# A change to a kernel

A Trainium2 kernel in Tile. Each change is traced through the code before it is run; then its result is given, and at the end why.

## The inputs

The reference program's inputs, by name, type and shape:

~~~text
x: float32 [16, 1024, 256]
adj: int32 [1024, 1024]
L0_gnn_mlp1_w: float32 [256, 512]
L0_gnn_mlp1_b: float32 [512]
L0_gnn_mlp2_w: float32 [512, 256]
L0_gnn_mlp2_b: float32 [256]
L0_gnn_W_fc: float32 [512, 512]
L0_gnn_a_fc: float32 [1024, 1]
L0_gnn_W_hand: float32 [256, 256]
L0_gnn_a_hand: float32 [512, 1]
L1_gnn_W: float32 [256, 256]
L1_gnn_a: float32 [512, 1]
~~~

## The kernel

This version passes the check below. Parts that the changes do not touch are left out, as marked.

~~~python
from contextlib import ExitStack
import concourse.bass as bass
import concourse.tile as tile
from concourse import mybir
from concourse._compat import with_exitstack
from concourse.masks import make_identity
F32 = mybir.dt.float32
BF16 = mybir.dt.bfloat16
I32 = mybir.dt.int32
U8 = mybir.dt.uint8
AF = mybir.ActivationFunctionType
OP = mybir.AluOpType
AX = mybir.AxisListType
PSUM = bass.MemoryType.PSUM
P = 128
HALF = 512
BIG = 1.0e30
EPS = 1e-5
SLOPE_A = 0.2
SLOPE_B = 0.01
from functools import partial
# ... lines 22 to 25 left out
def fast_path(ctx: ExitStack, tc: tile.TileContext, alarm, x, adj, w1, b1, w2, b2, w_fc, a_fc,
              w_hand, a_hand, w_l1, a_l1, out):
    nc = tc.nc
    NB, N, F = x.shape
    H = w1.shape[1]
    NT = N // P
    FC = F // P
    HC = H // P
    NH = N // HALF
    TH = HALF // P
    R = H + 2
    K = H + 1
    const = ctx.enter_context(tc.tile_pool(name="const", bufs=1))
    big = ctx.enter_context(tc.tile_pool(name="big", bufs=1))
    work = ctx.enter_context(tc.tile_pool(name="work", bufs=2))
    small = ctx.enter_context(tc.tile_pool(name="small", bufs=3))
    psum = ctx.enter_context(tc.tile_pool(name="psum", bufs=1, space=PSUM))
    dram = ctx.enter_context(tc.tile_pool(name="dram", bufs=1, space=bass.MemoryType.DRAM))
    def mm_psum(name):
        return psum.tile([P, HALF], F32, tag="mm", name=name, bufs=4)
# ... lines 46 to 49 left out
    def load_x(b, name):
        xt = big.tile([P, NT, F], F32, tag="x", name=f"{name}_{b}", bufs=2)
        nc.sync.dma_start(xt, x[b].rearrange("(t p) f -> p t f", p=P))
        return xt
# ... lines 54 to 64 left out
    nc.gpsimd.affine_select(out=upto, in_=upto, pattern=[[1, P]], compare_op=OP.is_ge, fill=0.0,
                            base=0, channel_multiplier=-1)
    after = const.tile([P, P], F32, name="after")
# ... lines 68 to 70 left out
    b1_sb = const.tile([P, HC], F32, name="b1_sb")
# ... lines 72 to 76 left out
    def attention_weight(src, vec, kc, fo, parts, name):
        per = fo // parts
        extra = 2 // parts
        lo = 0 if parts == 2 else extra
        t = const.tile([P, kc, parts, per + extra], F32, name=name)
        for g in range(parts):
            nc.sync.dma_start(
                t[:, :, g, lo:lo + per],
                src[:, g * per:(g + 1) * per].rearrange("(c p) f -> p c f", p=P))
        a_bc = big.tile([P, 2, fo], F32, tag="seq", name=name + "_a", bufs=2)
        nc.sync.dma_start(a_bc.rearrange("p s f -> p (s f)"), broadcast_rows(vec, 2 * fo))
        for s in range(2):
            col = t[:, :, s, per] if parts == 2 else t[:, :, 0, s]
            for c in range(kc):
                acc = small.tile([P, 2], F32, tag="wacc", name="wacc")
                for g in range(parts):
                    junk = work.tile([P, HALF], F32, tag="e1", name="wjunk")
                    nc.vector.scalar_tensor_tensor(
                        junk[:, :per], t[:, c, g, lo:lo + per], 1.0,
                        a_bc[:, s, g * per:(g + 1) * per], op0=OP.mult, op1=OP.mult,
                        accum_out=acc[:, g:g + 1])
                if parts == 2:
                    nc.vector.tensor_add(col[:, c:c + 1], acc[:, 0:1], acc[:, 1:2])
                else:
                    nc.vector.tensor_copy(col[:, c:c + 1], acc[:, 0:1])
        return t
    wfc_sb = attention_weight(w_fc, a_fc, HC, H, 2, "wfc_sb")
    w2_sb = const.tile([P, HC, F], F32, name="w2_sb")
# ... lines 105 to 111 stand in the diff
    nc.vector.memset(zero, 0.0)
    for k in range(2):
        for s in range(2):
            nc.sync.dma_start(fine_d[k][N:N + 1, s * K:(s + 1) * K], zero)
            nc.sync.dma_start(coarse_d[k][s * P:s * P + 1, s * K:(s + 1) * K], zero)
    edge = const.tile([P, NT, N], U8, name="edge")
    trouble = const.tile([P, 2], F32, name="trouble")
    nc.vector.memset(trouble, 0.0)
    def build_masks(t):
        valid = work.tile([P, N], BF16, tag="e1", name="valid")
        low = small.tile([P, NH + 1], F32, tag="low", name="low")
        for h in range(NH):
            a_t = work.tile([P, HALF], I32, tag="e2", name="adj_t")
            nc.sync.dma_start(a_t, adj[t * P:(t + 1) * P, h * HALF:(h + 1) * HALF])
            nc.vector.tensor_scalar(valid[:, h * HALF:(h + 1) * HALF], a_t, 0.0, None, op0=OP.is_gt)
            nc.vector.tensor_reduce(low[:, h:h + 1], a_t, AX.X, OP.min)
        nc.vector.tensor_reduce(low[:, NH:], valid, AX.X, OP.max)
        nc.vector.tensor_scalar(low[:, NH:], low[:, NH:], 0.5, None, op0=OP.subtract)
        none = small.tile([P, 1], F32, tag="none", name="none")
        nc.vector.tensor_scalar(none, low[:, NH:], 0.0, None, op0=OP.is_lt)
        nc.vector.tensor_scalar(valid, valid, none, None, op0=OP.max)
        bad = small.tile([P, NH + 1], F32, tag="bad", name="bad")
        nc.vector.tensor_scalar(bad, low, 0.0, None, op0=OP.is_lt)
        for h in range(NH + 1):
            nc.vector.tensor_max(trouble[:, 0:1], trouble[:, 0:1], bad[:, h:h + 1])
        pt = psum.tile([P, NT, P], BF16, tag="tr", name="mask_ps", bufs=2)
        for j in range(NT):
# ... lines 139 to 147 stand in the diff
    def row_broadcast(dst, col):
        for u in range(len(col)):
            nc.tensor.transpose(dst[:, u * P:(u + 1) * P], col[u].to_broadcast([P, P]), ident)
    class Norm:
        def __init__(self, get_x, b, which):
            self.get_x, self.name = get_x, f"{which}_{b}"
            self.mv = self.hT = None
        def stats(self, t):
            if self.mv is None:
                self.mv = small.tile([P, NT, nc.vector.BN_AGGR_DIM], F32, tag="mv",
                                     name=f"mv{self.name}")
                self.rstd = small.tile([P, NT], F32, tag="rstd", name=f"rstd{self.name}")
            st = small.tile([P, nc.vector.BN_STATS_DIM], F32, tag="stats", name="stats")
            nc.vector.bn_stats(st, self.get_x()[:, t, :])
            nc.vector.bn_aggr(self.mv[:, t, :], st)
        def root(self, h):
            r = self.rstd[:, h * TH:(h + 1) * TH]
            nc.gpsimd.tensor_scalar_add(r, self.mv[:, h * TH:(h + 1) * TH, 1], EPS)
            nc.gpsimd.tensor_tensor(r, r, power[:, :TH], OP.pow)
        def turn(self, t):
            h, u = divmod(t, TH)
            if self.hT is None:
                self.hT = big.tile([P, FC, N], F32, tag="hT", name=f"hT{self.name}", bufs=2)
# ... lines 171 to 178 left out
            if u == TH - 1:
# ... lines 180 to 182 left out
        def stats_steps(self, h):
            return [partial(self.stats, t) for t in half(h)] + [partial(self.root, h)]
        def turn_steps(self, h):
            return [partial(self.turn, t) for t in half(h)]
    def half(h):
        return range(h * TH, (h + 1) * TH)
    class Masked:
        def __init__(self, get_hT, w_sb, slope, b, which):
            self.get_hT, self.w_sb, self.slope, self.name = get_hT, w_sb, slope, f"{which}_{b}"
            self.hm = None
            self.att = {}
            self.out = {}
        def project(self, t):
            if self.hm is None:
                self.hm = big.tile([P, NT, 2 + F + 1], F32, tag="hm", name=f"hm{self.name}",
                                   bufs=1)
                nc.gpsimd.memset(self.hm[:, :, 2 + F:], 1.0)
            ps = mm_psum(f"p{self.name}_{t}")
# ... lines 201 to 210 left out
        def vectors(self):
            slope = self.slope
            f1, f2 = self.hm[:, :, 0], self.hm[:, :, 1]
            ext_ps = tr_psum(f"extps{self.name}")
            row_broadcast(ext_ps[:, :2 * P], cols(self.ext))
            top = small.tile([P, 4], F32, tag="top", name=f"top{self.name}")
            nc.vector.tensor_reduce(top[:, 0:1], ext_ps[:, :P], AX.X, OP.max)
            nc.vector.tensor_reduce(top[:, 1:2], ext_ps[:, P:2 * P], AX.X, OP.min)
            g = small.tile([P, NT], F32, tag="g", name=f"g{self.name}")
            nc.vector.tensor_scalar(g, f1, top[:, 0:1], 0.0, op0=OP.add, op1=OP.max)
            nc.vector.tensor_scalar(top[:, 2:3], top[:, 0:1], slope - 1.0, None, op0=OP.mult)
            nc.vector.tensor_scalar(top[:, 3:4], top[:, 0:1], -slope, None, op0=OP.mult)
            nc.vector.scalar_tensor_tensor(trouble[:, 1:2], top[:, 0:1], top[:, 1:2],
                                           trouble[:, 1:2], op0=OP.subtract, op1=OP.max)
            self.qwd = qwd = small.tile([P, 3, NT], F32, tag="qwd", name=f"qwd{self.name}")
            nc.scalar.activation(qwd[:, 0, :], g, AF.Exp, scale=slope - 1.0)
            nc.scalar.activation(qwd[:, 1, :], f2, AF.Exp, bias=top[:, 2:3], scale=1.0 - slope)
            nc.scalar.activation(qwd[:, 2, :], f2, AF.Exp, bias=top[:, 3:4], scale=slope)
            nc.vector.tensor_scalar_max(qwd[:, 1, :], qwd[:, 1, :], W_MIN)
            nc.vector.tensor_scalar_max(qwd[:, 2, :], qwd[:, 2, :], D_MIN)
        def row(self):
            rows_ps = bc_psum(f"rowsps{self.name}")
            row_broadcast(rows_ps, cols(self.qwd[:, 0, :]))
            self.rows = work.tile([P, N], F32, tag="rows", name=f"rows{self.name}")
            nc.scalar.copy(self.rows, rows_ps)
# ... lines 236 to 253 stand in the diff
            ps, name = self.out[t], f"{self.name}_{t}"
            rec = small.tile([P, 1], F32, tag="rec1", name=f"rec{name}")
            nc.vector.reciprocal(rec, ps[:, F:F + 1])
            e = self.e = work.tile([P, F], F32, tag="e2", name=f"e{name}")
            nc.vector.tensor_scalar(e, ps[:, :F], rec, 0.0, op0=OP.mult, op1=OP.min)
            pos = work.tile([P, F], F32, tag="e1", name=f"pos{name}")
            nc.scalar.activation(pos, ps[:, :F], AF.Relu, scale=rec)
            nc.scalar.activation(e, e, AF.Exp)
            nc.scalar.activation(e, e, AF.Exp, bias=neg1)
            nc.gpsimd.tensor_add(pos, pos, o_nat[:, t, :])
            nc.gpsimd.tensor_add(e, e, pos)
            self.out[t] = e
        def update(self, t, xt):
            nc.vector.scalar_tensor_tensor(xt[:, t, :], self.out[t], 0.0, xt[:, t, :], op0=OP.max,
                                           op1=OP.add)
    class Gnn1(Masked):
        def finish(self, t, xt, b):
            ps = self.out[t]
            rec = small.tile([P, 1], F32, tag="rec1", name=f"rec{self.name}_{t}")
# ... lines 273 to 279 stand in the diff
    class Dense:
        def __init__(self, b):
# ... lines 282 to 287 stand in the diff
                self.resT = big.tile([P, HC, N], F32, tag="resT", name=f"resT_{self.b}", bufs=2)
            ps = mm_psum(f"m1_{self.b}_{h}_{c}")
            for kc in range(FC):
                nc.tensor.matmul(ps, lhsT=w1_sb[:, kc, c * P:(c + 1) * P],
                                 rhs=hT[:, kc, h * HALF:(h + 1) * HALF],
                                 start=(kc == 0), stop=(kc == FC - 1))
            nc.scalar.activation(self.resT[:, c, h * HALF:(h + 1) * HALF], ps, AF.Relu,
                                 bias=b1_sb[:, c:c + 1])
        def project(self, t, g):
            if self.h_nat is None:
                self.h_nat = big.tile([P, NT, 2, F + 1], F32, tag="seq", name=f"hnat_{self.b}",
                                      bufs=2)
                self.fs = small.tile([P, 2, NT], F32, tag="fs", name=f"fs_{self.b}")
            ps = mm_psum(f"h_{self.b}_{t}_{g}")
            for kc in range(HC):
                nc.tensor.matmul(ps[:, :F + 1], lhsT=self.resT[:, kc, t * P:(t + 1) * P],
                                 rhs=wfc_sb[:, kc, g, :], start=(kc == 0), stop=(kc == HC - 1))
            nc.scalar.copy(self.h_nat[:, t, g, :], ps[:, :F + 1])
            if g == 0:
                nc.gpsimd.tensor_copy(self.fs[:, 0, t:t + 1], self.h_nat[:, t, 0, F:])
                nc.gpsimd.memset(self.h_nat[:, t, 0, F:], 1.0)
        def row(self):
            b = self.b
# ... lines 311 to 315 left out
            self.r2 = work.tile([P, N], F32, tag="rows", name=f"r2_{b}")
            nc.scalar.copy(self.r2, r2_ps)
            ext_ps = tr_psum(f"extdps_{b}")
            row_broadcast(ext_ps[:, :P], [ext])
            self.top = small.tile([P, 3], F32, tag="topd", name=f"topd_{b}")
            nc.vector.tensor_reduce(self.top[:, 0:1], ext_ps[:, :P], AX.X, OP.max)
            nc.vector.tensor_scalar(self.top[:, 1:2], self.top[:, 0:1], -1.0, None, op0=OP.mult)
            nc.vector.tensor_scalar(self.top[:, 2:3], self.top[:, 0:1], -SLOPE_A, None,
                                    op0=OP.mult)
            self.ranks = small.tile([P, 3, NT], F32, tag="rank", name=f"rank_{b}")
            nc.gpsimd.memset(self.ranks[:, 0, :], 0.0)
            self.place = small.tile([P, NT], I32, tag="place", name=f"place_{b}")
        def rank(self, t):
            r2, rank = self.r2, self.ranks
            s = self.fs[:, 1, t:t + 1]
            junk = work.tile([P, N], U8, tag="junk", name=f"junk_{self.b}_{t}", bufs=1)
            if t:
                nc.vector.tensor_scalar(junk[:, :t * P], r2[:, :t * P], s, None, op0=OP.is_le,
                                        op1=OP.add, accum_out=rank[:, 0, t:t + 1])
            nc.vector.tensor_scalar(junk[:, t * P:], r2[:, t * P:], s, None, op0=OP.is_lt,
                                    op1=OP.add, accum_out=rank[:, 1, t:t + 1])
            nc.vector.scalar_tensor_tensor(junk[:, t * P:(t + 1) * P], r2[:, t * P:(t + 1) * P], s,
                                           after, op0=OP.is_equal, op1=OP.mult,
                                           accum_out=rank[:, 2, t:t + 1])
            nc.vector.scalar_tensor_tensor(self.place[:, t:t + 1], rank[:, 0, t:t + 1],
                                           rank[:, 1, t:t + 1], rank[:, 2, t:t + 1], op0=OP.add,
# ... lines 342 to 351 stand in the diff
            nc.vector.tensor_scalar(self.q, f1, self.top[:, 0:1], 0.0, op0=OP.add, op1=OP.max)
            nc.scalar.activation(self.q, self.q, AF.Exp, scale=SLOPE_A - 1.0)
            self.signs = small.tile([P, NT], F32, tag="signs", name=f"signs_{self.b}")
        def sign(self, t):
            junk = work.tile([P, N], mybir.dt.int8, tag="junk2", name=f"junk2_{self.b}_{t}",
                             bufs=1)
            nc.scalar.activation(junk, self.r2, AF.Sign, bias=self.fs[:, 0, t:t + 1],
                                 accum_out=self.signs[:, t:t + 1])
        def count(self):
            self.k = k = small.tile([P, 2, NT], I32, tag="k", name=f"k_{self.b}")
            nc.vector.tensor_scalar(k[:, 0, :], self.signs, -0.5, N / 2, op0=OP.mult, op1=OP.add)
# ... lines 363 to 369 stand in the diff
            nc.scalar.activation(self.bd[:, 0, :], xs[:, :, K], AF.Exp, bias=self.top[:, 1:2],
                                 scale=1.0)
            nc.scalar.activation(self.bd[:, 1, :], xs[:, :, K], AF.Exp, bias=self.top[:, 2:3],
                                 scale=SLOPE_A)
            self.tt = big.tile([P, NT, K], F32, tag="seq", name=f"tt_{b}", bufs=2)
            self.all_t = work.tile([P, K], F32, tag="all", name=f"all_{b}", bufs=1)
            nc.gpsimd.memset(self.tt[:, 0, :], 0.0)
        def sum_before(self, r):
            xs, bd, tt = self.xs, self.bd, self.tt
            if r == 0:
                nc.vector.tensor_scalar(tt[:, 1, :], xs[:, 0, :K], bd[:, 1, 0:1], None, op0=OP.mult)
            else:
                nc.vector.scalar_tensor_tensor(tt[:, r + 1, :] if r + 1 < NT else self.all_t,
                                               xs[:, r, :K], bd[:, 1, r:r + 1], tt[:, r, :],
                                               op0=OP.mult, op1=OP.add)
        def write_before(self):
            nc.sync.dma_start(fine_d[self.b % 2][:N, :K].rearrange("(p r) f -> p r f", p=P),
                              self.tt)
        def sum_behind(self, r):
            xs, bd = self.xs, self.bd
            if r == NT - 1:
                nc.vector.tensor_scalar(xs[:, r, :K], xs[:, r, :K], bd[:, 0, r:r + 1], None,
                                        op0=OP.mult)
            else:
                nc.vector.scalar_tensor_tensor(xs[:, r, :K], xs[:, r, :K], bd[:, 0, r:r + 1],
                                               xs[:, r + 1, :K], op0=OP.mult, op1=OP.add)
        def write_behind(self):
            nc.sync.dma_start(fine_d[self.b % 2][:N, K:].rearrange("(p r) f -> p r f", p=P),
                              self.xs[:, :, :K])
        def carry(self, s):
            lhsT, total = ((upto, self.all_t), (after, self.xs[:, 0, :]))[s]
            carry = work.tile([P, K], F32, tag="carry", name=f"carry_{self.b}_{s}", bufs=2)
            for lo, n in ((0, F + 1), (F + 1, F)):
                ps = mm_psum(f"carry_{self.b}_{s}_{lo}")
                nc.tensor.matmul(ps[:, :n], lhsT=lhsT, rhs=total[:, lo:lo + n], start=True,
                                 stop=True)
                nc.scalar.copy(carry[:, lo:lo + n], ps[:, :n])
            coarse = coarse_d[self.b % 2]
            nc.sync.dma_start(coarse[:P, K:] if s else coarse[1:P + 1, :K], carry)
        def gather(self, h, coarse, u):
            if h not in self.got:
                self.got[h] = big.tile([P, TH, 2 * K], F32, tag="seq", name=f"got_{self.b}_{h}",
                                       bufs=2)
            t = h * TH + u
# ... lines 414 to 418 left out
        def share(self, h):
            got = self.got[h]
            qh = self.q[:, h * TH:(h + 1) * TH]
            self.den = den = small.tile([P, 2, TH], F32, tag="den", name=f"den_{self.b}_{h}")
# ... lines 423 to 426 left out
        def mean(self, h, u):
            got, den, name = self.got[h], self.den, f"{self.b}_{h}_{u}"
            part = work.tile([P, K], F32, tag="part", name=f"part_{name}")
            nc.scalar.activation(part, got[:, u, :K], AF.Copy, scale=den[:, 1, u:u + 1])
            hp = self.hps[u] = work.tile([P, K], F32, tag="hp", name=f"hp_{name}", bufs=TH)
            nc.vector.scalar_tensor_tensor(hp, got[:, u, K:], den[:, 0, u:u + 1], part,
                                           op0=OP.mult, op1=OP.add)
        def merge(self, h, c):
            ps = self.ps = tr_psum(f"hpT_{self.b}_{h}_{c}")
            lo = c * P + (c >= HC // 2)
            for u in range(TH):
                nc.tensor.transpose(ps[:, u * P:(u + 1) * P], self.hps[u][:, lo:lo + P], ident)
# ... lines 439 to 447 left out
        def merge_steps(self, h):
            def step(c):
                if c:
                    last = self.e
                if c < HC:
# ... lines 453 to 455 left out
            return [partial(step, c) for c in range(HC + 1)]
        def mlp2(self, h, c):
            if self.oT is None:
                self.oT = big.tile([P, FC, N], F32, tag="hT", name=f"oT_{self.b}", bufs=2)
            ps = mm_psum(f"m2_{self.b}_{h}_{c}")
            for kc in range(HC):
                nc.tensor.matmul(ps, lhsT=w2_sb[:, kc, c * P:(c + 1) * P],
                                 rhs=self.resT[:, kc, h * HALF:(h + 1) * HALF],
                                 start=(kc == 0), stop=(kc == HC - 1))
            nc.scalar.activation(self.oT[:, c, h * HALF:(h + 1) * HALF], ps, AF.Relu,
                                 bias=b2_sb[:, c:c + 1])
        def natural(self, q):
            if self.o_nat is None:
                self.o_nat = big.tile([P, NT, F], F32, tag="onat", name=f"onat_{self.b}", bufs=1)
# ... lines 470 to 474 left out
                                        self.oT[:, c, t * P:(t + 1) * P], ident)
            nc.scalar.activation(self.o_nat[:, 2 * q:2 * q + 2, :],
                                 ps.rearrange("p (u f) -> p u f", u=2), AF.Identity, bias=neg1)
    PERIOD = 142.0
    xn = {0: x_first}
    xs = {}
    norm1, norm2, dense, gnn0, gnn1 = {}, {}, {}, {}, {}
    def load_first(b):
        xn[b] = load_x(b, "xn")
    def load_again(b):
        xs[b] = load_x(b, "x")
    for b in range(NB):
        dense[b] = Dense(b)
        norm1[b] = Norm(lambda b=b: xn[b], b, 0)
        norm2[b] = Norm(lambda b=b: xs[b], b, 1)
        gnn0[b] = Gnn0(lambda b=b: dense[b].oT, wh_sb, SLOPE_A, b, "a")
        gnn1[b] = Gnn1(lambda b=b: norm2[b].hT, wl_sb, SLOPE_B, b, "b")
    def each(f, *ranges):
        out = [()]
        for r in ranges:
            out = [o + (i,) for o in out for i in r]
        return [partial(f, *o) for o in out]
    def first_norm(t0, b):
# ... lines 498 to 505 stand in the diff
        for lo, hi, first, last in spans:
# ... lines 507 to 534 stand in the diff
            at(t0 + 118 + 10.5 * h, t0 + 125 + 10.5 * h, each(d.mlp2, [h], range(FC)))
            at(t0 + 125 + 10.5 * h, t0 + 128.5 + 10.5 * h, each(gnn0[b].project, half(h)))
        at(t0 + 139.2, t0 + 139.2, [gnn0[b].extremes])
        at(t0 + 139.3, t0 + 139.9, each(d.natural, range(NT // 2)))
    def weigh_first(t0, b):
# ... lines 540 to 585 stand in the diff
        base = b * PERIOD
        weigh_first(base, b)
        masked_first(base, b)
        masked_second(base, b)
        if b + 1 < NB:
            dense_begin(base, b + 1)
            dense_sums(base, b + 1)
# ... lines 593 to 599 stand in the diff
        for _, _, step in sorted(table, key=lambda entry: entry[:2]):
            step()
    nc.vector.tensor_scalar(trouble[:, 1:2], trouble[:, 1:2], SPREAD, None, op0=OP.is_gt)
    nc.vector.tensor_max(trouble[:, 0:1], trouble[:, 0:1], trouble[:, 1:2])
    all_ps = tr_psum("all_ps")
    row_broadcast(all_ps[:, :P], [trouble[:, 0:1]])
    nc.vector.tensor_reduce(trouble[:, 1:2], all_ps[:, :P], AX.X, OP.max)
    nc.vector.tensor_copy(alarm, trouble[0:1, 1:2])
@with_exitstack
def general_path(ctx: ExitStack, tc: tile.TileContext, x, adj, w1, b1, w2, b2, w_fc, a_fc,
                  w_hand, a_hand, w_l1, a_l1, out):
    nc = tc.nc
    NB, N, F = x.shape
    H = w1.shape[1]
    NT = N // P
    FC = F // P
    HC = H // P
    NH = N // HALF
    TH = HALF // P
    const = ctx.enter_context(tc.tile_pool(name="const", bufs=1))
    big = ctx.enter_context(tc.tile_pool(name="big", bufs=1))
    work = ctx.enter_context(tc.tile_pool(name="work", bufs=2))
    small = ctx.enter_context(tc.tile_pool(name="small", bufs=3))
    psum = ctx.enter_context(tc.tile_pool(name="psum", bufs=1, space=PSUM))
    def mm_psum(name):
        return psum.tile([P, HALF], F32, tag="mm", name=name, bufs=4)
# ... lines 626 to 629 left out
    def load_x(b):
        xt = big.tile([P, NT, F], F32, tag="x", name=f"x_{b}", bufs=2)
        nc.sync.dma_start(xt, x[b].rearrange("(t p) f -> p t f", p=P))
        return xt
# ... lines 634 to 646 left out
    b1_sb = const.tile([P, HC], F32, name="b1_sb")
# ... lines 648 to 652 left out
    def attention_weight(src, vec, kc, fo, parts, first, name):
# ... lines 654 to 659 left out
        a_bc = big.tile([P, 2, fo], F32, tag="hnat", name=name + "_a", bufs=1)
# ... lines 661 to 676 left out
    wfc_sb = attention_weight(w_fc, a_fc, HC, H, 2, 1, "wfc_sb")
    w2_sb = const.tile([P, HC, F], F32, name="w2_sb")
# ... lines 679 to 681 left out
    valid = [const.tile([P, NT, N], U8, name=f"valid{k}") for k in range(2)]
    masked = [const.tile([P, NT, N], U8, name=f"masked{k}") for k in range(2)]
    empty = [const.tile([P, NT], F32, name=f"empty{k}") for k in range(2)]
    def build_masks(t):
        for h in range(NH):
            a_t = work.tile([P, HALF], I32, tag="w", name="adj_t")
            nc.sync.dma_start(a_t, adj[t * P:(t + 1) * P, h * HALF:(h + 1) * HALF])
            for k, cmp in enumerate((OP.is_gt, OP.not_equal)):
                nc.vector.tensor_scalar(valid[k][:, t, h * HALF:(h + 1) * HALF], a_t, 0.0, None,
                                        op0=cmp)
        for k in range(2):
# ... lines 693 to 696 left out
            miss = work.tile([P, N], BF16, tag="e1", name="miss")
# ... lines 698 to 703 left out
    def norm_transpose(xt, b, which):
        stats = small.tile([P, NT, nc.vector.BN_STATS_DIM], F32, tag="stats", name="stats")
        mv = small.tile([P, NT, nc.vector.BN_AGGR_DIM], F32, tag="mv", name="mv")
        for t in range(NT):
            nc.vector.bn_stats(stats[:, t, :], xt[:, t, :])
            nc.vector.bn_aggr(mv[:, t, :], stats[:, t, :])
# ... lines 710 to 712 left out
        hT = big.tile([P, FC, N], F32, tag="hT", name=f"hT{which}_{b}", bufs=2)
        for h in range(NH):
            ps = [tr_psum(f"nt{which}_{b}_{h}_{c}") for c in range(FC)]
            for u in range(TH):
                t = h * TH + u
                hn = work.tile([P, F], F32, tag="hn", name=f"hn{which}_{b}_{t}")
                nc.vector.tensor_scalar(hn, xt[:, t, :], mv[:, t, 0:1], rstd[:, t:t + 1],
# ... lines 720 to 728 left out
    def cols(t2d, first=0, n=None):
        n = t2d.shape[1] if n is None else n
        return [t2d[:, first + u:first + u + 1] for u in range(n)]
    def dense_attention(h_nat, b, resT):
# ... lines 733 to 741 left out
        nc.scalar.activation(bd[:, 0, :], f2, AF.Exp, bias=top[:, 1:2], scale=1.0)
        nc.scalar.activation(bd[:, 1, :], f2, AF.Exp, bias=top[:, 2:3], scale=SLOPE_A)
# ... lines 744 to 751 left out
        for h in range(NH):
            rows_ps = bc_psum(f"rows_{b}_{h}")
            row_broadcast(rows_ps[:, 0, :], cols(ac[:, 0, :], h * TH, TH))
            row_broadcast(rows_ps[:, 1, :], cols(ac[:, 1, :], h * TH, TH))
            rows = work.tile([P, 2, HALF], F32, tag="rows", name=f"rowsd_{b}_{h}")
            nc.scalar.copy(rows, rows_ps)
            att = []
            part = work.tile([P, HALF], F32, tag="part", name=f"part_{b}_{h}", bufs=1)
            for j in range(NT):
                w = work.tile([P, HALF], F32, tag="w", name=f"wd_{b}_{h}_{j}")
                nc.scalar.activation(w, rows[:, 1, :], AF.Copy, scale=bd[:, 1, j:j + 1])
                a_t = big.tile([P, HALF], F32, tag="att", name=f"attd_{b}_{h}_{j}", bufs=16)
                nc.vector.scalar_tensor_tensor(a_t, rows[:, 0, :], bd[:, 0, j:j + 1], w,
                                               op0=OP.mult, op1=OP.max)
                if j == 1:
                    nc.vector.tensor_add(part, att[0], a_t)
                elif j > 1:
                    nc.vector.tensor_add(part, part, a_t)
                att.append(a_t)
            accs = {}
            def products(c):
                accs[c] = mm_psum(f"acc_{b}_{h}_{c}")
                lo = 1 + (c % 2) * P
                for j in range(NT):
                    nc.tensor.matmul(accs[c], lhsT=h_nat[:, j, c // 2, lo:lo + P], rhs=att[j],
# ... lines 777 to 779 left out
            for u in range(TH):
                nc.tensor.matmul(sums[:, u:u + 1], lhsT=part[:, u * P:(u + 1) * P], rhs=ones,
                                 start=True, stop=True)
            rec = small.tile([P, TH], F32, tag="rec", name=f"rec_{b}_{h}")
            nc.vector.reciprocal(rec, sums[:, :TH])
# ... lines 785 to 788 left out
            for c in range(HC):
# ... lines 790 to 800 left out
    def project(hT, w_sb, kc, name):
        t_out = big.tile([P, NT, 2 + F + 1], F32, tag="hm", name=name, bufs=1)
        nc.gpsimd.memset(t_out[:, :, 2 + F:], 1.0)
        for t in range(NT):
            ps = mm_psum(f"{name}_{t}")
# ... lines 806 to 810 left out
    def masked_attention(hm, k, slope, name, finish):
# ... lines 812 to 818 left out
        g = work.tile([P, N], F32, tag="g", name=f"g_{name}", bufs=1)
        nc.scalar.activation(g, r2f, AF.Identity, bias=lift[:, 1:2])
        mx = small.tile([P, NT], F32, tag="mx", name=f"mx_{name}")
        for t in range(NT):
            junk = work.tile([P, N], BF16, tag="junk", name=f"junk_{name}_{t}", bufs=1)
# ... lines 824 to 835 left out
        for h in range(NH):
            rows_ps = bc_psum(f"rowsps_{name}_{h}")
            row_broadcast(rows_ps[:, 0, :], cols(uv[:, 0, :], h * TH, TH))
            row_broadcast(rows_ps[:, 1, :], cols(uv[:, 1, :], h * TH, TH))
            rows = work.tile([P, 2, HALF], F32, tag="rows", name=f"rows_{name}_{h}")
            nc.scalar.copy(rows, rows_ps)
            att = []
            for j in range(NT):
                w = work.tile([P, HALF], F32, tag="w", name=f"w_{name}_{h}_{j}")
                nc.scalar.activation(w, rows[:, 1, :], AF.Identity, bias=sf2[:, j:j + 1])
                a_t = big.tile([P, HALF], F32, tag="att", name=f"att_{name}_{h}_{j}", bufs=16)
                nc.vector.scalar_tensor_tensor(a_t, rows[:, 0, :], hm[:, j, 1:2], w, op0=OP.add,
                                               op1=OP.max)
                nc.vector.scalar_tensor_tensor(a_t, masked[k][:, j, h * HALF:(h + 1) * HALF], -BIG,
                                               a_t, op0=OP.mult, op1=OP.min)
                nc.scalar.activation(a_t, a_t, AF.Exp)
                att.append(a_t)
            for u in range(TH):
                ps = mm_psum(f"o_{name}_{h}_{u}")
                for j in range(NT):
                    nc.tensor.matmul(ps[:, :F + 1], lhsT=att[j][:, u * P:(u + 1) * P],
                                     rhs=hm[:, j, 2:], start=(j == 0), stop=(j == NT - 1))
                finish(h * TH + u, ps)
    def mlp1(hT, b):
        resT = big.tile([P, HC, N], F32, tag="resT", name=f"resT_{b}", bufs=1)
        for h in range(NH):
            for c in range(HC):
                ps = mm_psum(f"m1_{b}_{h}_{c}")
# ... lines 864 to 870 left out
    def fc_tile(b):
        return big.tile([P, NT, 2, F + 1], F32, tag="hnat", name=f"hnat_{b}", bufs=1)
    def project_fc(resT, h_nat, b, tiles):
        for t in tiles:
            for g in range(2):
                ps = mm_psum(f"h_{b}_{t}_{g}")
                for kc in range(HC):
                    nc.tensor.matmul(ps[:, :F + 1], lhsT=resT[:, kc, t * P:(t + 1) * P],
                                     rhs=wfc_sb[:, kc, g, :], start=(kc == 0), stop=(kc == HC - 1))
                nc.scalar.copy(h_nat[:, t, g, :], ps[:, :F + 1])
    def mlp2(resT, b):
        oT = big.tile([P, FC, N], F32, tag="hT", name=f"oT_{b}", bufs=2)
        for h in range(NH):
            for c in range(FC):
                ps = mm_psum(f"m2_{b}_{h}_{c}")
                for kc in range(HC):
                    nc.tensor.matmul(ps, lhsT=w2_sb[:, kc, c * P:(c + 1) * P],
                                     rhs=resT[:, kc, h * HALF:(h + 1) * HALF],
                                     start=(kc == 0), stop=(kc == HC - 1))
                nc.scalar.activation(oT[:, c, h * HALF:(h + 1) * HALF], ps, AF.Relu,
                                     bias=b2_sb[:, c:c + 1])
        hm = project(oT, wh_sb, FC, f"hm0_{b}")
        o_nat = big.tile([P, NT, F], F32, tag="onat", name=f"onat_{b}", bufs=1)
        for q in range(NT // 2):
# ... lines 895 to 900 left out
            nc.scalar.activation(o_nat[:, 2 * q:2 * q + 2, :],
                                 ps.rearrange("p (u f) -> p u f", u=2), AF.Identity, bias=neg1)
        return hm, o_nat
    def finish_gnn0(xt, o_nat, b):
        def finish(t, ps):
            rec = small.tile([P, 1], F32, tag="rec1", name=f"rec0_{b}_{t}")
            nc.vector.reciprocal(rec, ps[:, F:F + 1])
            e = work.tile([P, F], F32, tag="e2", name=f"e0_{b}_{t}")
            nc.vector.tensor_scalar(e, ps[:, :F], rec, 0.0, op0=OP.mult, op1=OP.min)
            pos = work.tile([P, F], F32, tag="e1", name=f"pos_{b}_{t}")
            nc.scalar.activation(pos, ps[:, :F], AF.Relu, scale=rec)
            nc.scalar.activation(e, e, AF.Exp)
            nc.scalar.activation(e, e, AF.Exp, bias=neg1)
            nc.gpsimd.tensor_add(pos, pos, o_nat[:, t, :])
            nc.gpsimd.tensor_add(e, e, pos)
            nc.vector.scalar_tensor_tensor(xt[:, t, :], e, 0.0, xt[:, t, :], op0=OP.max, op1=OP.add)
        return finish
    def finish_gnn1(xt, b):
        def finish(t, ps):
            rec = small.tile([P, 1], F32, tag="rec1", name=f"rec1_{b}_{t}")
            nc.vector.reciprocal(rec, ps[:, F:F + 1])
            r = work.tile([P, F], F32, tag="e1", name=f"r_{b}_{t}")
            nc.scalar.activation(r, ps[:, :F], AF.Relu, scale=rec)
            nc.gpsimd.tensor_add(xt[:, t, :], xt[:, t, :], r)
            if t % TH == TH - 1:
                t0 = t - TH + 1
                nc.sync.dma_start(out[b, t0 * P:(t + 1) * P, :].rearrange("(t p) f -> p t f", p=P),
                                  xt[:, t0:t + 1, :])
        return finish
# ... lines 930 to 932 left out
    for b in range(NB):
        xt, more = x_next, b + 1 < NB
# ... lines 935 to 940 left out
        hm, o_nat = mlp2(resT, b)
        if more:
            resT = mlp1(norm_transpose(x_next, b + 1, 0), b + 1)
        masked_attention(hm, 0, SLOPE_A, f"a_{b}", finish_gnn0(xt, o_nat, b))
# ... lines 945 to 947 left out
        hm = project(norm_transpose(xt, b, 1), wl_sb, FC, f"hm1_{b}")
        if more:
            project_fc(resT, h_nat, b + 1, range(NT // 2, NT))
        masked_attention(hm, 1, SLOPE_B, f"b_{b}", finish_gnn1(xt, b))
def two_layer_gat(tc, *args):
    nc = tc.nc
    with tc.tile_pool(name="alarm", bufs=1) as pool:
        alarm = pool.tile([1, 1], I32, name="alarm")
        fast_path(tc, alarm, *args)
        with tc.If(nc.values_load(alarm[0:1, 0:1], min_val=0, max_val=1,
                                  skip_runtime_bounds_check_because="it is 0 or 1") > 0):
# ... lines 959 to 961 left out
def kernel(**inputs):
# ... lines 963 to 967 left out
    for name in _INS:
        a = _np.ascontiguousarray(inputs[name])
        arrays[f"in_{name}_dram"] = a
        args.append(nc.dram_tensor(f"in_{name}_dram", a.shape, mybir.dt.from_np(a.dtype),
                                   kind="ExternalInput").ap())
    args.append(nc.dram_tensor("out_0_dram", inputs['x'].shape, F32, kind="ExternalOutput").ap())
# ... lines 974 to 977 left out
~~~

## The check

Each version is built for the chip and then run in the instruction-level simulator with its race detector on. The run must end, and the outputs must be finite and agree with the reference within bounds. A version can fail by a data race, a semaphore race, a deadlock, NaN or inf, wrong values, a read of memory that it has not written, or a refusal by the build. The simulator fills memory that was never written with NaN and refuses most reads of bytes that still belong to an earlier tile. Tile gives a tile its slot at its first write; tiles of one tag take their slots in the order in which the code first writes them, while other ready work may be reordered; a deadlock over slots is found when the kernel is built.

## Change 1, to the kernel above

~~~diff
--- before.py
+++ after.py
@@ -105,7 +105,7 @@
     nc.sync.dma_start(w2_sb, w2.rearrange("(c p) o -> p c o", p=P))
     wh_sb = attention_weight(w_hand, a_hand, FC, F, 1, "wh_sb")
     wl_sb = attention_weight(w_l1, a_l1, FC, F, 1, "wl_sb")
-    sorted_d = [dram.tile([N, R], F32, name=f"sorted{k}") for k in range(2)]
+    sorted_d = [nc.dram_tensor(f"sorted{k}", [N, R], F32, kind="Internal").ap() for k in range(2)]
     fine_d = [dram.tile([N + 1, 2 * K], F32, name=f"fine{k}") for k in range(2)]
     coarse_d = [dram.tile([P + 1, 2 * K], F32, name=f"coarse{k}") for k in range(2)]
     zero = work.tile([1, K], F32, tag="carry", name="zero", bufs=2)
@@ -139,9 +139,16 @@
             nc.tensor.transpose(pt[:, j, :], valid[:, j * P:(j + 1) * P], ident16)
         nc.vector.tensor_copy(edge[:, :, t * P:(t + 1) * P], pt)
     table = []
+    PAIR = 2 * P
+    NQ = N // PAIR
+    ATT = 16
     def at(lo, hi, steps):
         for i, step in enumerate(steps):
             table.append((lo + (hi - lo) * i / len(steps), len(table), step))
+    def wait_for(later, earlier, reason):
+        tc.add_manual_dep(later.ins, earlier.ins.name,
+                          mybir.DependencyInfo(mybir.DependencyClass.Sync,
+                                               mybir.DependencyReason.DATA), reason=reason)
     def cols(t2d, first=0, n=None):
         n = t2d.shape[1] if n is None else n
         return [t2d[:, first + u:first + u + 1] for u in range(n)]
@@ -236,18 +243,19 @@
         def scale(self, j):
             nc.scalar.activation(self.hm[:, j, 2:], self.hm[:, j, 2:], AF.Copy,
                                  scale=self.qwd[:, 2, j:j + 1])
-        def weight(self, h, j):
-            a_t = big.tile([P, HALF], F32, tag="att", name=f"att{self.name}_{h}_{j}", bufs=12)
-            nc.vector.scalar_tensor_tensor(a_t, self.rows[:, h * HALF:(h + 1) * HALF],
+        def weight(self, q, j):
+            a_t = big.tile([P, PAIR], F32, tag="att", name=f"att{self.name}_{q}_{j}", bufs=ATT)
+            nc.vector.scalar_tensor_tensor(a_t, self.rows[:, q * PAIR:(q + 1) * PAIR],
                                            self.qwd[:, 1, j:j + 1],
-                                           edge[:, j, h * HALF:(h + 1) * HALF], op0=OP.max,
+                                           edge[:, j, q * PAIR:(q + 1) * PAIR], op0=OP.max,
                                            op1=OP.mult)
-            self.att[h, j] = a_t
-        def product(self, t):
-            h, u = divmod(t, TH)
-            ps = self.out[t] = mm_psum(f"o{self.name}_{t}")
-            for j in range(NT):
-                nc.tensor.matmul(ps[:, :F + 1], lhsT=self.att[h, j][:, u * P:(u + 1) * P],
+            self.att[q, j] = a_t
+        def product(self, q, j):
+            for t in (2 * q, 2 * q + 1):
+                if j == 0:
+                    self.out[t] = mm_psum(f"o{self.name}_{t}")
+                nc.tensor.matmul(self.out[t][:, :F + 1],
+                                 lhsT=self.att[q, j][:, (t % 2) * P:(t % 2 + 1) * P],
                                  rhs=self.hm[:, j, 2:], start=(j == 0), stop=(j == NT - 1))
     class Gnn0(Masked):
         def finish(self, t, o_nat):
@@ -273,7 +281,7 @@
             nc.vector.reciprocal(rec, ps[:, F:F + 1])
             r = work.tile([P, F], F32, tag="e1", name=f"r{self.name}_{t}")
             nc.scalar.activation(r, ps[:, :F], AF.Relu, scale=rec)
-            nc.gpsimd.tensor_add(xt[:, t, :], xt[:, t, :], r)
+            nc.vector.tensor_add(xt[:, t, :], xt[:, t, :], r)
         def store(self, h, xt, b):
             nc.sync.dma_start(out[b, h * HALF:(h + 1) * HALF, :].rearrange("(t p) f -> p t f", p=P),
                               xt[:, h * TH:(h + 1) * TH, :])
@@ -282,6 +290,7 @@
             self.b = b
             self.resT = self.h_nat = self.oT = self.o_nat = None
             self.hps = {}
+            self.writers = []
             self.got = {}
         def mlp1(self, h, c, hT):
             if self.resT is None:
@@ -342,10 +351,12 @@
                                            op1=OP.add)
         def scatter(self, t):
             made = nc.gpsimd.indirect_dma_start(
-                out=sorted_d[self.b % 2][:, :],
+                out=sorted_d[self.b % 2],
                 out_offset=bass.IndirectOffsetOnAxis(ap=self.place[:, t:t + 1], axis=0),
                 in_=self.h_nat[:, t].rearrange("p g f -> p (g f)"), in_offset=None)
-            tc.declare_no_dep(made.ins, group=f"scatter{self.b}", reason="distinct rows")
+            if self.b >= 2:
+                wait_for(made, dense[self.b - 2].reader, "the buffer is read")
+            self.writers.append(made)
         def query(self):
             f1 = self.fs[:, 0, :]
             self.q = small.tile([P, NT], F32, tag="qd", name=f"qd_{self.b}")
@@ -363,7 +374,10 @@
             nc.vector.tensor_scalar(k[:, 1, :], k[:, 0, :], 3, None, op0=OP.arith_shift_right)
         def read_sorted(self):
             self.xs = big.tile([P, NT, R], F32, tag="seq", name=f"xs_{self.b}", bufs=2)
-            nc.sync.dma_start(self.xs, sorted_d[self.b % 2].rearrange("(p r) f -> p r f", p=P))
+            self.reader = nc.sync.dma_start(
+                self.xs, sorted_d[self.b % 2].rearrange("(p r) f -> p r f", p=P))
+            for made in self.writers:
+                wait_for(self.reader, made, "rows of the buffer")
         def sums_begin(self):
             b, xs = self.b, self.xs
             self.bd = small.tile([P, 2, NT], F32, tag="bd", name=f"bd_{b}")
@@ -498,8 +512,8 @@
         n = norm1[b]
         at(t0 - 22, t0 - 18, n.stats_steps(0))
         at(t0 - 18, t0 - 14, n.stats_steps(1))
-        at(t0 - 2, t0 + 1, n.turn_steps(0))
-        at(t0 + 1, t0 + 4, n.turn_steps(1))
+        at(t0 + 6, t0 + 9, n.turn_steps(0))
+        at(t0 + 11, t0 + 14, n.turn_steps(1))
     def first_mlp(spans, b):
         d = dense[b]
         steps = [lambda h=h, c=c: d.mlp1(h, c, norm1[b].hT) for h in range(NH) for c in range(HC)]
@@ -507,28 +521,28 @@
             at(lo, hi, steps[first:last])
     def dense_begin(t0, b):
         d = dense[b]
-        at(t0 + 4, t0 + 18, [partial(d.project, t, 1) for t in range(NT)])
+        at(t0 + 0, t0 + 18, [partial(d.project, t, 1) for t in range(NT)])
         at(t0 + 18, t0 + 34, [partial(d.project, t, 0) for t in range(NT)])
-        at(t0 + 21, t0 + 22, [d.row])
+        at(t0 + 20, t0 + 20, [d.row])
         at(t0 + 22.5, t0 + 37.5, each(d.rank, range(NT)))
         at(t0 + 24.4, t0 + 39.4, each(d.scatter, range(NT)))
         at(t0 + 40, t0 + 40, [d.query])
-        at(t0 + 41, t0 + 41, [d.read_sorted])
+        at(t0 + 39, t0 + 39, [d.read_sorted])
     def dense_sums(t0, b):
         d = dense[b]
-        at(t0 + 51, t0 + 51, [d.sums_begin])
-        at(t0 + 52, t0 + 60, each(d.sum_before, range(NT)))
-        at(t0 + 60, t0 + 60, [d.write_before])
-        at(t0 + 60, t0 + 69, each(d.sum_behind, range(NT - 1, -1, -1)))
-        at(t0 + 69, t0 + 69, [d.write_behind])
-        at(t0 + 64, t0 + 81, each(d.sign, range(NT)))
-        at(t0 + 71.5, t0 + 72.5, each(d.carry, range(2)))
-        at(t0 + 81, t0 + 81, [d.count])
+        at(t0 + 49, t0 + 49, [d.sums_begin])
+        at(t0 + 49.5, t0 + 57, each(d.sum_before, range(NT)))
+        at(t0 + 57, t0 + 57, [d.write_before])
+        at(t0 + 57, t0 + 65, each(d.sum_behind, range(NT - 1, -1, -1)))
+        at(t0 + 65, t0 + 65, [d.write_behind])
+        at(t0 + 62, t0 + 78, each(d.sign, range(NT)))
+        at(t0 + 67, t0 + 67, each(d.carry, range(2)))
+        at(t0 + 78.5, t0 + 78.5, [d.count])
     def dense_end(t0, b):
         d = dense[b]
         for h in range(NH):
-            at(t0 + 88 + 11 * h, t0 + 92 + 11 * h, each(d.gather, [h], [0], range(TH)))
-            at(t0 + 92 + 11 * h, t0 + 99 + 11 * h, each(d.gather, [h], [1], range(TH)))
+            at(t0 + 84 + 4 * h, t0 + 88 + 4 * h, each(d.gather, [h], [0], range(TH)))
+            at(t0 + 92 + 7 * h, t0 + 99 + 7 * h, each(d.gather, [h], [1], range(TH)))
             at(t0 + 104 + 9 * h, t0 + 104 + 9 * h, [partial(d.share, h)])
             at(t0 + 104 + 9 * h, t0 + 107 + 9 * h, each(d.mean, [h], range(TH)))
             at(t0 + 107 + 9 * h, t0 + 116 + 9 * h, d.merge_steps(h))
@@ -540,46 +554,56 @@
         m = gnn0[b]
         at(t0 + 0.9, t0 + 0.9, [m.vectors])
         at(t0 + 5, t0 + 5, [m.row])
-        at(t0 + 6, t0 + 12, each(m.scale, range(NT)))
-        at(t0 + 6, t0 + 13, each(m.weight, [0], range(NT)))
-        at(t0 + 13, t0 + 17, each(m.weight, [1], range(TH)))
+        at(t0 + 6, t0 + 18, each(m.scale, range(NT)))
+        at(t0 + 9, t0 + 11, each(m.weight, [0], range(NT)))
+        at(t0 + 14, t0 + 18, each(m.weight, [1], range(NT)))
     def masked_first(t0, b):
         m = gnn0[b]
         at(t0 + 8, t0 + 8, [partial(load_again, b)])
-        at(t0 + 34, t0 + 62, each(m.product, range(NT)))
-        at(t0 + 47.6, t0 + 48, each(m.weight, [1], range(TH, NT)))
-        at(t0 + 37.5, t0 + 65.5, [lambda t=t: m.finish(t, dense[b].o_nat) for t in range(NT)])
-        at(t0 + 42.5, t0 + 70.5, [lambda t=t: m.update(t, xs[b]) for t in range(NT)])
+        at(t0 + 34, t0 + 62, each(m.product, range(NQ), range(NT)))
+        at(t0 + 38, t0 + 45, each(m.weight, [2], range(NT)))
+        at(t0 + 45, t0 + 52, each(m.weight, [3], range(NT)))
+        for q in range(NQ):
+            for t in (2 * q, 2 * q + 1):
+                lo = t0 + 41.1 + 7 * q + (t % 2)
+                at(lo, lo, [lambda t=t: m.finish(t, dense[b].o_nat)])
+                at(lo + 4, lo + 4, [lambda t=t: m.update(t, xs[b])])
         n = norm2[b]
+        for t in range(NT):
+            lo = t0 + 45.5 + 7 * (t // 2) + t % 2
+            at(lo, lo, [partial(n.stats, t)])
         for h in range(NH):
-            at(t0 + 43.5 + 14 * h, t0 + 57.5 + 14 * h, each(n.stats, half(h)))
-            at(t0 + 55 + 14 * h, t0 + 55 + 14 * h, [partial(n.root, h)])
-        at(t0 + 57, t0 + 60, n.turn_steps(0))
-        at(t0 + 70.5, t0 + 73, n.turn_steps(1))
+            at(t0 + 54 + 14 * h, t0 + 54 + 14 * h, [partial(n.root, h)])
+        at(t0 + 62, t0 + 62, n.turn_steps(0))
+        at(t0 + 69, t0 + 70, n.turn_steps(1))
     def masked_second(t0, b):
         m = gnn1[b]
-        at(t0 + 62, t0 + 66, each(m.project, half(0)))
+        at(t0 + 64, t0 + 68, each(m.project, half(0)))
         at(t0 + 73, t0 + 77, each(m.project, half(1)))
         at(t0 + 77.2, t0 + 77.2, [m.extremes])
         at(t0 + 80, t0 + 80, [m.vectors])
         at(t0 + 84, t0 + 84, [m.row])
         at(t0 + 84.1, t0 + 87.4, each(m.scale, range(NT)))
-        at(t0 + 84.2, t0 + 87.5, each(m.weight, [0], range(NT)))
-        at(t0 + 88.5, t0 + 92, each(m.weight, [1], range(TH)))
-        at(t0 + 88, t0 + 116, each(m.product, range(NT)))
-        at(t0 + 101.6, t0 + 102, each(m.weight, [1], range(TH, NT)))
-        at(t0 + 91.5, t0 + 119.5, [lambda t=t: m.finish(t, xs[b], b) for t in range(NT)])
+        at(t0 + 84.2, t0 + 87.8, each(m.weight, [0], range(NT)))
+        at(t0 + 88.5, t0 + 92, each(m.weight, [1], range(NT)))
+        at(t0 + 88, t0 + 116, each(m.product, range(NQ), range(NT)))
+        at(t0 + 92, t0 + 96, each(m.weight, [2], range(NT)))
+        at(t0 + 99, t0 + 102, each(m.weight, [3], range(NT)))
+        for q in range(NQ):
+            for t in (2 * q, 2 * q + 1):
+                lo = t0 + 95.1 + 7 * q + t % 2
+                at(lo, lo, [lambda t=t: m.finish(t, xs[b], b)])
         for h in range(NH):
-            at(t0 + 105 + 14 * h, t0 + 105 + 14 * h, [lambda h=h: m.store(h, xs[b], b)])
+            at(t0 + 104 + 14 * h, t0 + 104 + 14 * h, [lambda h=h: m.store(h, xs[b], b)])
     base = -1 * PERIOD
-    first_norm(base, 0)
-    first_mlp([(base + 4, base + 4, 0, 2 * HC)], 0)
-    dense_begin(base + 5, 0)
+    first_norm(base - 15, 0)
+    first_mlp([(base, base, 0, 2 * HC)], 0)
+    dense_begin(base, 0)
     at(base + 5, base + 5, [partial(load_first, 1)])
     first_norm(base + 60, 1)
     first_mlp([(base + 66, base + 80, 0, 2 * HC)], 1)
     at(base + 51.5, base + 87.5, each(build_masks, range(NT)))
-    dense_sums(base + 5, 0)
+    dense_sums(base, 0)
     dense_end(base, 0)
     at(base + 70, base + 70, [partial(load_first, 2)])
     for b in range(NB):
@@ -593,7 +617,7 @@
             dense_end(base, b + 1)
         if b + 2 < NB:
             first_norm(base, b + 2)
-            first_mlp([(base + 66, base + 71, 0, 3), (base + 77, base + 87, 3, 2 * HC)], b + 2)
+            first_mlp([(base + 63, base + 63, 0, 1), (base + 68, base + 73, 1, 4), (base + 77, base + 87, 4, 2 * HC)], b + 2)
         if b + 3 < NB:
             at(base + 20, base + 20, [partial(load_first, b + 3)])
     with tc.manual_schedule():
~~~

### Trace

1. The hunks, in order.
 - `sorted_d` changes from Tile DRAM tiles to `nc.dram_tensor(... kind="Internal")`.
 - `PAIR`, `NQ`, `ATT` and the helper `wait_for` are added.
 - `weight` and `product` go from halves to pairs: tag `att` becomes [P, 256] with 16 bufs, and two `mm` tiles are open at once.
 - `Gnn1.finish` moves its add from gpsimd to vector.
 - `scatter` and `read_sorted` get manual edges and the list `writers`.
 - `first_norm` moves its turns by 8 to 10 units, and the `dense_*` times move.
 - `weigh_first`, `masked_first` and `masked_second` are rescheduled.
 - The start-up calls for batch 0 move, and the last hunk changes the `first_mlp` spans of `b + 2`.

2. Constants. `ps.rearrange("p (u f) -> p u f", u=2)` on a 512-column bank gives F = 256, so FC = 2. `project` covers H columns as two groups of F, so H = 512, HC = 4 and K = 513. The shift by 3 in `count` goes with NT = 8, so N = 1024, NH = 2, TH = 4 and NQ = 4.

3. `sorted_d`. Does every write of a buffer precede its read? Scatters sit at 24.4 + 15·t/8; the first is 24.4 and the last 37.525. `read_sorted` at 39 therefore finds eight entries in `writers`, and `wait_for(self.reader, made, ...)` adds a Sync edge to each. For reuse, batch 2 scatters into buffer 0 after `wait_for(made, dense[self.b - 2].reader, ...)`, and that reader has itself waited for batch 0's scatters. The Trainium skill says that only a DMA's completion semaphore orders a dependent DMA, and Sync edges ask for such waits. Two scatters of one batch write distinct places. These edges cover the pairs.

4. Scatter's order against rank: ranks sit at 22.5 + 15·t/8, so the last is 35.625, before 37.525. `query` at 40 precedes `sums_begin` at 49. `project(t, 1)` at 0 to 15.75 precedes `row` at 20. `row` reads `fs[:, 1]` and perhaps more in its hidden lines; the printed part does not decide.

5. Att slots. `weight` [0] and [1] make 16 tiles, filling ATT = 16. Pair 2 starts at t0 + 38, where slots are freed by `product(0, j)` from 34 to 40.125; tile (2, j) waits for the release of (0, j), which PE issues without needing pair 2. Pair 3 at 45 takes the slots of pair 1, whose products run from 41. Bytes: 12·2048 = 24576 before, 16·1024 = 16384 now, so space shrinks.

6. PSUM. Can two open accumulators exhaust `mm`? `product(q, 0)` takes two of four slots, and pair q + 1 takes the other two at t0 + 41 + 7q while the finishes of pair q stand at 41.1 and 42.1. Pair q + 2 then waits for those finishes, which need only products already issued. Between 34 and 62 no other `mm` user is scheduled: dense projections end at 32, and `mlp1` returns at 63. Each tile takes a bank of its own, so `start=(j == 0)` on one does not clear the other's bits. Nothing cycles here.

7. `Gnn1.finish` on VectorE: `xt` and `r` are SBUF fp32 and start at partition 0, so the operands are legal.

8. `first_norm` in the steady loop. For `first_norm(base, b + 2)`, turns now fall at base + 6 to 8.25 and base + 11 to 13.25. The matching `mlp1` starts at base + 63. Closed. For batch 0, `first_norm(base - 15, 0)` puts turns at base − 9 to −6.75 and −4 to −1.75, before `first_mlp([(base, base, 0, 2 * HC)], 0)`. Dense projections at base come after it by table index. Closed too.

9. `first_norm` for batch 1. The call `first_norm(base + 60, 1)` is unchanged, and so is `first_mlp([(base + 66, base + 80, 0, 2 * HC)], 1)`. Do the turns still precede the reads?
 - Before: turns of half 0 at t0 − 2 = base + 58 up to 60.25, half 1 at 61 up to 63.25, all before 66.
 - Now: `at(t0 + 6, t0 + 9, n.turn_steps(0))` gives base + 66, 66.75, 67.5, 68.25. `at(t0 + 11, t0 + 14, ...)` gives 71, 71.75, 72.5, 73.25.
 - `mlp1` steps: spacing 14/8 = 1.75. (0,0) at 66, (0,1) at 67.75, (0,2) at 69.5, (0,3) at 71.25, (1,0) at 73, (1,1) at 74.75.

10. Order at equal time. The table entry is `(lo, len(table), step)`, sorted by the first two. `first_norm` registers earlier, so turn(0) runs first and creates `self.hT`. Then `mlp1(0, 0, norm1[1].hT)` runs, with turn(1), turn(2) and turn(3) still to come.

11. What does that `mlp1` read? `rhs=hT[:, kc, h * HALF:(h + 1) * HALF]` with h = 0 covers columns 0 to 511, that is node tiles 0 to 3. Only turn(0) has been traced, which can supply at most tile 0. The printed `if u == TH - 1:` suggests that the copy into `hT` comes only with turn(3) at 68.25; its body is left out, but under either reading columns 128 to 511 have no writer in code order. Step (0,1) at 67.75 has the same defect, and (1,0) at 73 precedes turn(7) at 73.25.

12. Can Tile repair the order? Dependencies are taken from access history as instructions are traced, so a later write becomes a write after this read rather than its source. No manual edge touches `hT`. `norm1[1].hT` is the second tile of tag `hT` with bufs=2, after `norm1[0].hT`, so its slot had no earlier owner: the bytes are unwritten. Had a slot been reused, they would be another tile's.

13. Weighing. The DRAM edges, the paired accumulators and the att ring all hold. The start-up of batch 1 does not: the shift in `first_norm` was matched for batch 0 but not for batch 1, and this holds on every schedule because code order fixes it. The forecast is a read of `hT` before it is written. If the read were let through, NaN would follow from it, and a build that trips on a tile without a slot is the lesser alternative.

Verdict before the run: it reads memory that it has not written, or goes out of bounds (chance of passing: 4 in 100).

### Result

The version read memory that it had not written, or went out of bounds.

~~~text
RuntimeError: Attempt to read data for sbuf tensor hT0_1_704 (id: 145) accessed memory that's uninitialized
~~~

## Trying a fix

Steps 9 to 11 found this: `hT0_1` in the message is `Norm` with `which` 0 and `b` 1, read by batch 1's `mlp1`. The repair must put all eight turns first; moving `first_mlp` leaves the turns clear of the `build_masks` transposes.

~~~diff
--- before.py
+++ after.py
@@ -602,5 +602,5 @@
     at(base + 5, base + 5, [partial(load_first, 1)])
     first_norm(base + 60, 1)
-    first_mlp([(base + 66, base + 80, 0, 2 * HC)], 1)
+    first_mlp([(base + 74, base + 88, 0, 2 * HC)], 1)
     at(base + 51.5, base + 87.5, each(build_masks, range(NT)))
     dense_sums(base, 0)
~~~

The last turn stands at base + 73.25 and the first `mlp1` now at base + 74, so every column of `hT0_1` has its writer first. The last `mlp1`, at base + 86.25, still precedes batch 1's projections at time 0. No tile is added, and no other `mm` user is scheduled between the first `mlp1` at base + 74 and the last at base + 86.25. The remaining risk is a second fault that this stop hid, most likely around the hand-made edges on `sorted_d`. Chance of passing: 77 in 100.

The patched version passed the check.

The run confirms that order in the table was the fault; it was not run on a chip. The patch cures it. It does not bear out that a repair "must put all eight turns first": a step of `mlp1` with h = 0 reads only tiles 0 to 3. The patch gives up the earlier placing of `mlp1` at 66. Another place to mend, not run, is `first_norm(base + 60, 1)`, moved earlier. That the eight turns write every column of `hT0_1` rests on left-out lines of `turn`; the printed lines alone do not show it. No run tested the other hunks alone.

## Why change 1 failed

Tile builds its dependencies from the access history as instructions are traced, so a reader issued before its writers does not wait for them. Here the sorted table fixes that order. Before the change the same two calls were safe, since the helper's offsets put the turns at base + 58 to 63.25, ahead of 66. By the code a chip would be harmed as well: the matmul would take whatever bytes stood there into batch 1 (not run).

The trace in hindsight. The forecast was right. The deciding steps, 9 to 12, hold, and their times recount correctly.

Step 2 infers N = 1024 from the shift by 3, and step 11 leans on the left-out body of `turn`, though it holds under both readings it gives. Step 4 says that `row` reads `fs[:, 1]`, which no printed line of `row` shows, and leaves open its hidden lines. Steps 5 and 6 recount the times of `masked_first` alone and leave those of `masked_second` untraced.

The patched version passes, so in the simulator the DRAM edges, the attention ring and the paired accumulators of steps 3 to 6 hold together; that settles nothing about the chip.

To carry over. When a change shifts offsets inside a helper that places steps in a time table, recompute the absolute times for every caller, start-up calls included, and check that each writer still sorts before its reader.
